# Output path of the last session tile and the timing of the session-input loads

A Trainium2 kernel in raw Bass, reviewed for correctness before it was run.

## The reference

~~~python
import numpy as np
import jax
import jax.numpy as jnp
def _softmax(x, axis=-1):
    return jax.nn.softmax(x, axis=axis)
def _gelu(x):
    return jax.nn.gelu(x, approximate=True)
def _silu(x):
    return jax.nn.silu(x)
def _sigmoid(x):
    return jax.nn.sigmoid(x)
def _layernorm(x, axis=-1, eps=1e-05):
    m = jnp.mean(x, axis=axis, keepdims=True)
    v = jnp.var(x, axis=axis, keepdims=True)
    return (x - m) / jnp.sqrt(v + eps)
def _scatter_add(tgt, idx, src, axis=0):
    return tgt.at[idx].add(src)
def _segment_sum(src, seg, n):
    return jax.ops.segment_sum(src, seg, n)
kernel_name = 'mk_rec_standalone_d1_rec_r8_397bb0'
def setup_inputs(seed: int=0):
    np.random.seed(seed)
    _w = jnp.asarray
    def _rec_inputs():
        import jax
        import jax.numpy as jnp
        _rk = jax.random.key(seed)
        r_items = jnp.stack([jax.random.randint(jax.random.fold_in(jax.random.fold_in(_rk, 1), 0), (2048,), 76, 99919, jnp.int32), jax.random.randint(jax.random.fold_in(jax.random.fold_in(_rk, 1), 1), (2048,), 55, 99454, jnp.int32), jax.random.randint(jax.random.fold_in(jax.random.fold_in(_rk, 1), 2), (2048,), 29, 99986, jnp.int32), jax.random.randint(jax.random.fold_in(jax.random.fold_in(_rk, 1), 3), (2048,), 67, 99935, jnp.int32), jax.random.randint(jax.random.fold_in(jax.random.fold_in(_rk, 1), 4), (2048,), 209, 99887, jnp.int32), jax.random.randint(jax.random.fold_in(jax.random.fold_in(_rk, 1), 5), (2048,), 176, 99942, jnp.int32), jax.random.randint(jax.random.fold_in(jax.random.fold_in(_rk, 1), 6), (2048,), 1, 99939, jnp.int32), jax.random.randint(jax.random.fold_in(jax.random.fold_in(_rk, 1), 7), (2048,), 31, 99945, jnp.int32), jax.random.randint(jax.random.fold_in(jax.random.fold_in(_rk, 1), 8), (2048,), 95, 99951, jnp.int32), jax.random.randint(jax.random.fold_in(jax.random.fold_in(_rk, 1), 9), (2048,), 13, 12482, jnp.int32), jax.random.randint(jax.random.fold_in(jax.random.fold_in(_rk, 1), 10), (2048,), 70, 99701, jnp.int32), jax.random.randint(jax.random.fold_in(jax.random.fold_in(_rk, 1), 11), (2048,), 146, 99964, jnp.int32), jax.random.randint(jax.random.fold_in(jax.random.fold_in(_rk, 1), 12), (2048,), 39, 12467, jnp.int32), jax.random.randint(jax.random.fold_in(jax.random.fold_in(_rk, 1), 13), (2048,), 6, 99887, jnp.int32), jax.random.randint(jax.random.fold_in(jax.random.fold_in(_rk, 1), 14), (2048,), 323, 99835, jnp.int32), jax.random.randint(jax.random.fold_in(jax.random.fold_in(_rk, 1), 15), (2048,), 131, 99917, jnp.int32), jax.random.randint(jax.random.fold_in(jax.random.fold_in(_rk, 1), 16), (2048,), 28, 99865, jnp.int32), jax.random.randint(jax.random.fold_in(jax.random.fold_in(_rk, 1), 17), (2048,), 20, 99962, jnp.int32), jax.random.randint(jax.random.fold_in(jax.random.fold_in(_rk, 1), 18), (2048,), 86, 99873, jnp.int32), jax.random.randint(jax.random.fold_in(jax.random.fold_in(_rk, 1), 19), (2048,), 18, 12488, jnp.int32), jax.random.randint(jax.random.fold_in(jax.random.fold_in(_rk, 1), 20), (2048,), 17, 99987, jnp.int32), jax.random.randint(jax.random.fold_in(jax.random.fold_in(_rk, 1), 21), (2048,), 231, 99946, jnp.int32), jax.random.randint(jax.random.fold_in(jax.random.fold_in(_rk, 1), 22), (2048,), 264, 99913, jnp.int32), jax.random.randint(jax.random.fold_in(jax.random.fold_in(_rk, 1), 23), (2048,), 32, 99861, jnp.int32), jax.random.randint(jax.random.fold_in(jax.random.fold_in(_rk, 1), 24), (2048,), 78, 99953, jnp.int32), jax.random.randint(jax.random.fold_in(jax.random.fold_in(_rk, 1), 25), (2048,), 90, 12459, jnp.int32), jax.random.randint(jax.random.fold_in(jax.random.fold_in(_rk, 1), 26), (2048,), 98, 99911, jnp.int32), jax.random.randint(jax.random.fold_in(jax.random.fold_in(_rk, 1), 27), (2048,), 104, 99805, jnp.int32), jax.random.randint(jax.random.fold_in(jax.random.fold_in(_rk, 1), 28), (2048,), 71, 99870, jnp.int32), jax.random.randint(jax.random.fold_in(jax.random.fold_in(_rk, 1), 29), (2048,), 185, 99594, jnp.int32), jax.random.randint(jax.random.fold_in(jax.random.fold_in(_rk, 1), 30), (2048,), 394, 99938, jnp.int32), jax.random.randint(jax.random.fold_in(jax.random.fold_in(_rk, 1), 31), (2048,), 116, 99794, jnp.int32), jax.random.randint(jax.random.fold_in(jax.random.fold_in(_rk, 1), 32), (2048,), 100, 99954, jnp.int32), jax.random.randint(jax.random.fold_in(jax.random.fold_in(_rk, 1), 33), (2048,), 17, 99946, jnp.int32), jax.random.randint(jax.random.fold_in(jax.random.fold_in(_rk, 1), 34), (2048,), 46, 99945, jnp.int32), jax.random.randint(jax.random.fold_in(jax.random.fold_in(_rk, 1), 35), (2048,), 19, 99949, jnp.int32), jax.random.randint(jax.random.fold_in(jax.random.fold_in(_rk, 1), 36), (2048,), 148, 99807, jnp.int32), jax.random.randint(jax.random.fold_in(jax.random.fold_in(_rk, 1), 37), (2048,), 64, 99906, jnp.int32), jax.random.randint(jax.random.fold_in(jax.random.fold_in(_rk, 1), 38), (2048,), 53, 99948, jnp.int32), jax.random.randint(jax.random.fold_in(jax.random.fold_in(_rk, 1), 39), (2048,), 14, 99978, jnp.int32), jax.random.randint(jax.random.fold_in(jax.random.fold_in(_rk, 1), 40), (2048,), 88, 99969, jnp.int32), jax.random.randint(jax.random.fold_in(jax.random.fold_in(_rk, 1), 41), (2048,), 1, 99884, jnp.int32), jax.random.randint(jax.random.fold_in(jax.random.fold_in(_rk, 1), 42), (2048,), 79, 99847, jnp.int32), jax.random.randint(jax.random.fold_in(jax.random.fold_in(_rk, 1), 43), (2048,), 45, 99942, jnp.int32), jax.random.randint(jax.random.fold_in(jax.random.fold_in(_rk, 1), 44), (2048,), 5, 12484, jnp.int32), jax.random.randint(jax.random.fold_in(jax.random.fold_in(_rk, 1), 45), (2048,), 213, 99855, jnp.int32), jax.random.randint(jax.random.fold_in(jax.random.fold_in(_rk, 1), 46), (2048,), 142, 99809, jnp.int32), jax.random.randint(jax.random.fold_in(jax.random.fold_in(_rk, 1), 47), (2048,), 62, 99821, jnp.int32), jax.random.randint(jax.random.fold_in(jax.random.fold_in(_rk, 1), 48), (2048,), 3, 99964, jnp.int32), jax.random.randint(jax.random.fold_in(jax.random.fold_in(_rk, 1), 49), (2048,), 82, 99919, jnp.int32)], axis=1)
        r_inputs = jnp.stack([jax.random.randint(jax.random.fold_in(jax.random.fold_in(_rk, 2), 0), (2048,), 55, 99965, jnp.int32), jax.random.randint(jax.random.fold_in(jax.random.fold_in(_rk, 2), 1), (2048,), 48, 12493, jnp.int32), jax.random.randint(jax.random.fold_in(jax.random.fold_in(_rk, 2), 2), (2048,), 149, 99818, jnp.int32), jax.random.randint(jax.random.fold_in(jax.random.fold_in(_rk, 2), 3), (2048,), 64, 99943, jnp.int32), jax.random.randint(jax.random.fold_in(jax.random.fold_in(_rk, 2), 4), (2048,), 83, 99948, jnp.int32), jax.random.randint(jax.random.fold_in(jax.random.fold_in(_rk, 2), 5), (2048,), 54, 99999, jnp.int32), jax.random.randint(jax.random.fold_in(jax.random.fold_in(_rk, 2), 6), (2048,), 215, 99939, jnp.int32), jax.random.randint(jax.random.fold_in(jax.random.fold_in(_rk, 2), 7), (2048,), 95, 99911, jnp.int32), jax.random.randint(jax.random.fold_in(jax.random.fold_in(_rk, 2), 8), (2048,), 33, 99809, jnp.int32), jax.random.randint(jax.random.fold_in(jax.random.fold_in(_rk, 2), 9), (2048,), 67, 99845, jnp.int32), jax.random.randint(jax.random.fold_in(jax.random.fold_in(_rk, 2), 10), (2048,), 35, 99948, jnp.int32), jax.random.randint(jax.random.fold_in(jax.random.fold_in(_rk, 2), 11), (2048,), 56, 99973, jnp.int32), jax.random.randint(jax.random.fold_in(jax.random.fold_in(_rk, 2), 12), (2048,), 30, 99941, jnp.int32), jax.random.randint(jax.random.fold_in(jax.random.fold_in(_rk, 2), 13), (2048,), 97, 99859, jnp.int32), jax.random.randint(jax.random.fold_in(jax.random.fold_in(_rk, 2), 14), (2048,), 23, 99998, jnp.int32), jax.random.randint(jax.random.fold_in(jax.random.fold_in(_rk, 2), 15), (2048,), 116, 99994, jnp.int32), jax.random.randint(jax.random.fold_in(jax.random.fold_in(_rk, 2), 16), (2048,), 148, 12495, jnp.int32), jax.random.randint(jax.random.fold_in(jax.random.fold_in(_rk, 2), 17), (2048,), 206, 99747, jnp.int32), jax.random.randint(jax.random.fold_in(jax.random.fold_in(_rk, 2), 18), (2048,), 37, 99628, jnp.int32), jax.random.randint(jax.random.fold_in(jax.random.fold_in(_rk, 2), 19), (2048,), 324, 12483, jnp.int32), jax.random.randint(jax.random.fold_in(jax.random.fold_in(_rk, 2), 20), (2048,), 89, 12495, jnp.int32), jax.random.randint(jax.random.fold_in(jax.random.fold_in(_rk, 2), 21), (2048,), 68, 99881, jnp.int32), jax.random.randint(jax.random.fold_in(jax.random.fold_in(_rk, 2), 22), (2048,), 2, 99711, jnp.int32), jax.random.randint(jax.random.fold_in(jax.random.fold_in(_rk, 2), 23), (2048,), 311, 99742, jnp.int32), jax.random.randint(jax.random.fold_in(jax.random.fold_in(_rk, 2), 24), (2048,), 53, 99950, jnp.int32), jax.random.randint(jax.random.fold_in(jax.random.fold_in(_rk, 2), 25), (2048,), 190, 99982, jnp.int32), jax.random.randint(jax.random.fold_in(jax.random.fold_in(_rk, 2), 26), (2048,), 216, 99910, jnp.int32), jax.random.randint(jax.random.fold_in(jax.random.fold_in(_rk, 2), 27), (2048,), 148, 99953, jnp.int32), jax.random.randint(jax.random.fold_in(jax.random.fold_in(_rk, 2), 28), (2048,), 137, 99935, jnp.int32), jax.random.randint(jax.random.fold_in(jax.random.fold_in(_rk, 2), 29), (2048,), 122, 12485, jnp.int32), jax.random.randint(jax.random.fold_in(jax.random.fold_in(_rk, 2), 30), (2048,), 8, 99927, jnp.int32), jax.random.randint(jax.random.fold_in(jax.random.fold_in(_rk, 2), 31), (2048,), 13, 99979, jnp.int32), jax.random.randint(jax.random.fold_in(jax.random.fold_in(_rk, 2), 32), (2048,), 120, 99930, jnp.int32), jax.random.randint(jax.random.fold_in(jax.random.fold_in(_rk, 2), 33), (2048,), 49, 99972, jnp.int32), jax.random.randint(jax.random.fold_in(jax.random.fold_in(_rk, 2), 34), (2048,), 134, 99879, jnp.int32), jax.random.randint(jax.random.fold_in(jax.random.fold_in(_rk, 2), 35), (2048,), 12, 99958, jnp.int32), jax.random.randint(jax.random.fold_in(jax.random.fold_in(_rk, 2), 36), (2048,), 168, 12497, jnp.int32), jax.random.randint(jax.random.fold_in(jax.random.fold_in(_rk, 2), 37), (2048,), 57, 99894, jnp.int32), jax.random.randint(jax.random.fold_in(jax.random.fold_in(_rk, 2), 38), (2048,), 231, 99987, jnp.int32), jax.random.randint(jax.random.fold_in(jax.random.fold_in(_rk, 2), 39), (2048,), 35, 99956, jnp.int32), jax.random.randint(jax.random.fold_in(jax.random.fold_in(_rk, 2), 40), (2048,), 23, 12490, jnp.int32), jax.random.randint(jax.random.fold_in(jax.random.fold_in(_rk, 2), 41), (2048,), 114, 99951, jnp.int32), jax.random.randint(jax.random.fold_in(jax.random.fold_in(_rk, 2), 42), (2048,), 0, 99894, jnp.int32), jax.random.randint(jax.random.fold_in(jax.random.fold_in(_rk, 2), 43), (2048,), 158, 99699, jnp.int32), jax.random.randint(jax.random.fold_in(jax.random.fold_in(_rk, 2), 44), (2048,), 28, 99839, jnp.int32), jax.random.randint(jax.random.fold_in(jax.random.fold_in(_rk, 2), 45), (2048,), 5, 99956, jnp.int32), jax.random.randint(jax.random.fold_in(jax.random.fold_in(_rk, 2), 46), (2048,), 69, 99986, jnp.int32), jax.random.randint(jax.random.fold_in(jax.random.fold_in(_rk, 2), 47), (2048,), 4, 99981, jnp.int32), jax.random.randint(jax.random.fold_in(jax.random.fold_in(_rk, 2), 48), (2048,), 55, 99931, jnp.int32), jax.random.randint(jax.random.fold_in(jax.random.fold_in(_rk, 2), 49), (2048,), 82, 99978, jnp.int32)], axis=1)
        r_alias_inputs = jax.random.randint(jax.random.fold_in(_rk, 3), (2048, 50), 0, 50, jnp.int32)
        return (r_items, r_inputs, r_alias_inputs)
    r_items, r_inputs, r_alias_inputs = _rec_inputs()
    def _L0_rec_setup():
        import jax, jax.numpy as jnp
        import numpy as np
        N = 12500
        D = 128
        B = 1024
        L = 50
        NNZ = 200000
        LAYERS = 2
        W_K = 12.0
        EPS = 1e-12
        def _l2norm(x):
            n = jnp.sqrt(jnp.sum(x * x, axis=-1, keepdims=True))
            return x / jnp.maximum(n, EPS)
        key = jax.random.key(seed)
        ks = jax.random.split(key, 12)
        stdv = 1.0 / np.sqrt(D)
        u = lambda k, shape: jax.random.uniform(k, shape, jnp.float32, -stdv, stdv)
        inp = {'items': jax.random.randint(ks[0], (B, L), 0, N), 'inputs': jax.random.randint(ks[1], (B, L), 0, N), 'alias_inputs': jax.random.randint(ks[2], (B, L), 0, L), 'adj_row': jnp.sort(jax.random.randint(ks[3], (NNZ,), 0, N)), 'adj_col': jax.random.randint(ks[4], (NNZ,), 0, N), 'adj_val': jax.random.uniform(ks[5], (NNZ,), jnp.float32), 'E': u(ks[6], (N, D)), 'pos_emb': u(ks[7], (L, D)), 'w1': u(ks[8], (2 * D, D)), 'w2': u(ks[9], (D, 1)), 'glu1_w': u(ks[10], (D, D)), 'glu1_b': jnp.zeros((D,), jnp.float32), 'glu2_w': u(ks[11], (D, D))}
        return inp
    _L0_rec_all = _L0_rec_setup()
    _L0_rec_in = {k: v for k, v in _L0_rec_all.items() if k in ('adj_row', 'adj_col', 'adj_val', 'E', 'pos_emb', 'w1', 'w2', 'glu1_w', 'glu1_b', 'glu2_w')}
    del _L0_rec_all
    return {'r_items': r_items, 'r_inputs': r_inputs, 'r_alias_inputs': r_alias_inputs, 'L0_rec_adj_row': _L0_rec_in['adj_row'], 'L0_rec_adj_col': _L0_rec_in['adj_col'], 'L0_rec_adj_val': _L0_rec_in['adj_val'], 'L0_rec_E': _L0_rec_in['E'], 'L0_rec_pos_emb': _L0_rec_in['pos_emb'], 'L0_rec_w1': _L0_rec_in['w1'], 'L0_rec_w2': _L0_rec_in['w2'], 'L0_rec_glu1_w': _L0_rec_in['glu1_w'], 'L0_rec_glu1_b': _L0_rec_in['glu1_b'], 'L0_rec_glu2_w': _L0_rec_in['glu2_w']}
def reference(r_items, r_inputs, r_alias_inputs, L0_rec_adj_row, L0_rec_adj_col, L0_rec_adj_val, L0_rec_E, L0_rec_pos_emb, L0_rec_w1, L0_rec_w2, L0_rec_glu1_w, L0_rec_glu1_b, L0_rec_glu2_w):
    import jax
    import jax.numpy as jnp
    def _L0_rec_ref(items, inputs, alias_inputs, adj_row, adj_col, adj_val, E, pos_emb, w1, w2, glu1_w, glu1_b, glu2_w):
        import jax, jax.numpy as jnp
        import numpy as np
        N = 12500
        D = 128
        B = 1024
        L = 50
        NNZ = 200000
        LAYERS = 2
        W_K = 12.0
        EPS = 1e-12
        def _l2norm(x):
            n = jnp.sqrt(jnp.sum(x * x, axis=-1, keepdims=True))
            return x / jnp.maximum(n, EPS)
        def spmm(h):
            return jax.ops.segment_sum(adj_val[:, None] * h[adj_col], adj_row, num_segments=N)
        h = E
        acc = E
        for _ in range(LAYERS):
            h = _l2norm(spmm(h))
            acc = acc + h
        graph_item_embs = acc / (LAYERS + 1)
        hidden = graph_item_embs[items]
        seq_hidden = jnp.take_along_axis(hidden, alias_inputs[..., None], axis=1)
        mask = (inputs != 0).astype(seq_hidden.dtype)[..., None]
        hs = jnp.sum(seq_hidden * mask, axis=1) / jnp.sum(mask, axis=1)
        pos = jnp.flip(pos_emb, axis=0)
        pos_b = jnp.broadcast_to(pos[None], (seq_hidden.shape[0], L, D))
        nh = jnp.tanh(jnp.concatenate([pos_b, seq_hidden], axis=-1) @ w1)
        nh = jax.nn.sigmoid(nh @ glu1_w.T + glu1_b + (hs @ glu2_w.T)[:, None, :])
        beta = nh @ w2 * mask
        sess_emb = jnp.sum(beta * seq_hidden, axis=1)
        select = W_K * _l2norm(sess_emb)
        scores = select @ _l2norm(graph_item_embs).T
        return scores
    y = _L0_rec_ref(r_items, r_inputs, r_alias_inputs, L0_rec_adj_row, L0_rec_adj_col, L0_rec_adj_val, L0_rec_E, L0_rec_pos_emb, L0_rec_w1, L0_rec_w2, L0_rec_glu1_w, L0_rec_glu1_b, L0_rec_glu2_w)
    return y
_drawn_inputs = setup_inputs
def setup_inputs(seed=0):
    import zlib
    import numpy as np
    out = dict(_drawn_inputs(seed))
    spreads = {'L0_rec_glu1_b': (0.0, 0.8)}
    factors = {'L0_rec_pos_emb': 8.0,
     'L0_rec_w1': 7.893,
     'L0_rec_w2': 5.146,
     'L0_rec_glu1_w': 6.606,
     'L0_rec_glu2_w': 26.914}
    for name, (base, spread) in spreads.items():
        noise = np.random.default_rng([zlib.crc32(name.encode()), seed]).standard_normal(out[name].shape)
        drawn = base * np.exp(spread * noise) if base else spread * noise
        out[name] = jnp.asarray(drawn.astype(out[name].dtype))
    for name, factor in factors.items():
        out[name] = (out[name] * factor).astype(out[name].dtype)
    return out
~~~

## The kernel before

This version passed the check below.

Parts that the change does not touch are left out, as marked.

~~~python
from contextlib import ExitStack
import concourse.bass as bass
from concourse import mybir
F32 = mybir.dt.float32
I32 = mybir.dt.int32
U32 = mybir.dt.uint32
ALU = mybir.AluOpType
ACT = mybir.ActivationFunctionType
AX_X = mybir.AxisListType.X
P = 128
EPS = 1e-12
W_K = 12.0
LAYERS = 2
FAR = 1e10
def build(nc, items, inputs, alias, adj_row, adj_col, adj_val, E, pos_emb, w1, w2,
          glu1_w, glu1_b, glu2_w, out):
    N, D = E.shape
    S, L = items.shape
    NNZ = adj_row.shape[0]
    assert D == P and S % P == 0 and L <= P
    TG = 8
    EG = TG * P
    NG = -(-NNZ // EG)
    HG = NG // 2
    TAIL = NNZ - (NG - 1) * EG
    TAIL_T = -(-TAIL // P)
    assert NG == 2 * HG and HG <= P
    NT = -(-N // P)
    NQ = -(-NT // 4)
    NP_ = NT * P
    LAST_T = N - (NT - 1) * P
    assert NT <= L * 2
    MG = 4 * P * NNZ // N // EG
    NM = NG // MG
    LATE = 2
    assert 4 * P == 1 << ((4 * P).bit_length() - 1) and 4 * P % MG == 0
    assert MG == TG == 8 and NM == NQ - 1 and NG - NM * MG == 4
    Q0, Q1 = NM - 1, NM
    def quad(q):
        return min(4, NT - 4 * q)
    T = S // P
    CH = [list(range(4 * c, min(4 * c + 4, L))) for c in range(-(-L // 4))]
    NC = len(CH)
    assert T % 2 == 0 and NC % 2 == 1
    IDX_L = 5
    IDX_C = L // IDX_L
    IDX_U = T // MG
    assert T % MG == 0 and IDX_C * IDX_U < NM
    SC = 500
    NS = N // SC
    BC = 3
    NB = -(-NS // BC)
    assert NS * SC == N and NS % 2 == 1 and NB % 2 == 1
    SCORE_AT = 4
    h1_dram = nc.dram_tensor("h1_rows", (NP_, D), F32).ap()
    graph_dram = nc.dram_tensor("graph_rows", (NP_, 2 * D), F32).ap()
    with ExitStack() as ctx:
        def sb(name, shape, dt=F32):
            return ctx.enter_context(nc.sbuf_tensor(name, shape, dt))
        def sem(name):
            return ctx.enter_context(nc.semaphore(name))
        sumT = sb("sumT", [P, N + P])
        seq0 = sb("seq0", [P, L * 2 * D])
        seq1 = sb("seq1", [P, L * 2 * D])
        seq = [x[:, :].rearrange("p (l d) -> p l d", l=L) for x in (seq0, seq1)]
        h1_rows = seq0[:, 0:NT * D].rearrange("p (t d) -> p t d", d=D)
        base_rows = seq1[:, 0:NT * D].rearrange("p (t d) -> p t d", d=D)
        def raw(n, dt=F32):
            v = seq0[0:HG, 2 * EG * n:2 * EG * (n + 1)]
            return (v if dt is F32 else v.bitcast(dt)).rearrange("g (h n) -> g h n", h=2)
        row_i, col_i, val_f = raw(0, I32), raw(1, I32), raw(2)
        row_f, tmp_f, col_f = raw(3), raw(4), raw(5)
        work = sb("work", [P, 3 * TG * NG + 2 * TG * D])
        table = work[:, 0:3 * TG * NG].rearrange("p (q g) -> p q g", g=NG)
        gath = work[:, 3 * TG * NG:].rearrange("p (s j d) -> p s j d", s=2, j=TG)
        nh = work[:, 0:NC * 4 * P].rearrange("p (c n) -> p c n", c=NC)
        onehot_b = sb("onehot", [P, TG * P])
        onehot = onehot_b[:, :].rearrange("p (j r) -> p j r", j=TG)
        two = onehot_b[:, :].rearrange("p (s n) -> p s n", s=2)
        stage_b = sb("stage", [P, 2 * BC * SC])
        stage = stage_b[:, :].rearrange("p (s n) -> p s n", s=2)
        items_i = stage_b[:, 0:T * L].bitcast(I32)
        alias_i = stage_b[:, T * L:2 * T * L].bitcast(I32)
        inputs_i = stage_b[:, 2 * T * L:3 * T * L].bitcast(I32)
        pick = stage_b[:, 3 * T * L:3 * T * L + IDX_L * L].rearrange("p (l m) -> p l m", l=IDX_L)
        gn_rows = stage_b[:, 0:4 * D].rearrange("p (j d) -> p j d", j=4)
        gn_T = stage_b[:, 4 * D:8 * D]
        g1_out = stage_b[:, 8 * D:12 * D].rearrange("p (j d) -> p j d", j=4)
        item_idx = sb("item_idx", [P, (T + 1) * L], U32)
        mask = sb("mask", [P, T * L])
        ident = sb("ident", [P, P])
        glu1T = sb("glu1T", [P, D])
        glu2T = sb("glu2T", [P, D])
        posT = sb("posT", [P, L])
        w2c = sb("w2c", [P, 1])
        b1c = sb("b1c", [P, 1])
        hs_acc = sb("hs_acc", [P, 4, D])
        sess_acc = sb("sess_acc", [P, 4, D])
        hsT = sb("hsT", [P, P])
        qT = sb("qT", [P, P])
        sessT = sb("sessT", [P, 2, P])
        rcnt3 = sb("rcnt3", [P, T])
        bm = sb("bm", [P, 2, 4])
        small = sb("small", [P, 8])
        square_dump = sb("square_dump", [P, D])
        h_sq, h_norm, h_inv, g_sq, g_norm, g_inv, g_scale = (sb("row_" + x, [P, 4]) for x in (
            "h_sq", "h_norm", "h_inv", "g_sq", "g_norm", "g_inv", "g_scale"))
        idx_l = sb("idx_l", [P, 2, IDX_L])
        idx_slot = sb("idx_slot", [P, 2, TG], U32)
# ... lines 110 to 121 left out
        bank = [ctx.enter_context(nc.psum_tensor(f"bank{b}", [P, 512], F32)) for b in range(8)]
# ... lines 123 to 139 left out
        s_window = sem("s_window")
        s_group = sem("s_group")
        s_sorted = sem("s_sorted")
        s_quadT = sem("s_quadT")
        s_zero = sem("s_zero")
        s_rowT = sem("s_rowT")
        s_ssq, s_norm, s_inv = sem("s_ssq"), sem("s_norm"), sem("s_inv")
        s_rows = sem("s_rows")
        s_h1 = sem("s_h1")
        s_gsq, s_gnorm, s_ginv = sem("s_gsq"), sem("s_gnorm"), sem("s_ginv")
        s_gn = sem("s_gn")
        s_gt, s_gtc = sem("s_gt"), sem("s_gtc")
        s_gcol = sem("s_gcol")
        s_g1, s_g1c = sem("s_g1"), sem("s_g1c")
        s_gst = sem("s_gst")
        s_gr = sem("s_gr")
        s_sidx_pad = sem("s_sidx_pad")
        s_sidx = sem("s_sidx")
        s_land = [[sem(f"s_land{i}_{c}") for c in range(NC)] for i in range(2)]
        s_g1t = sem("s_g1t")
        s_tanh = sem("s_tanh")
        s_mm2, s_qadd, s_sig = sem("s_mm2"), sem("s_qadd"), sem("s_sig")
        s_beta = sem("s_beta")
        s_free = sem("s_free")
        s_link, s_dec, s_pick = sem("s_link"), sem("s_dec"), sem("s_pick")
        s_bm, s_hsum, s_hred, s_sred = (sem(x) for x in ("s_bm", "s_hsum", "s_hred", "s_sred"))
        s_hs, s_hst, s_hsT, s_q, s_qT = (sem(x) for x in ("s_hs", "s_hst", "s_hsT", "s_q", "s_qT"))
        s_n2, s_nn, s_scale = sem("s_n2"), sem("s_nn"), sem("s_scale")
        s_sess, s_sesst, s_sessT = sem("s_sess"), sem("s_sesst"), sem("s_sessT")
        s_score = sem("s_score")
        s_scored = sem("s_scored")
        s_pool, s_sp = sem("s_pool"), sem("s_sp")
        s_out = [sem("s_out0"), sem("s_out1")]
        def edges(x, half):
            if half == 0:
                return x[0:HG * EG].rearrange("(g n) -> g n", n=EG)
            return x[HG * EG:(NG - 1) * EG].rearrange("(g n) -> g n", n=EG)
        def by_tile(x):
            return x.rearrange("(p t) l -> p (t l)", t=T)
        graph_v = graph_dram.rearrange("(t p) c -> p t c", p=P)
        h1_v = h1_dram.rearrange("(t p) c -> p t c", p=P)
        out_v = out.rearrange("(p t) n -> p t n", t=T)
        def landed(layer, i, slot, j):
            per_layer = HG - (slot == 1 and j >= TAIL_T)
            return i * 16 + 16 * (1 + layer * per_layer)
        def macro(m, body, layer, beside):
            for k in range(MG):
                body(m * MG + k, m * (MG // 2) + k // 2, k % 2, TG)
                beside(k)
        def layer_steps(eng, layer, body, ordered, one, finish, after, closing, index=None, masks=None, start=0):
            def nothing(k):
                pass
            def finish_beside(q):
                def beside(k):
                    if k in after:
                        with eng.If_eq(ordered, one):
                            for part, at in enumerate(after):
                                if at == k:
                                    finish(q, part, q * MG + (layer * NG + MG + LATE))
                return beside
            def finish_whole(q, groups):
                for part in range(len(after)):
                    finish(q, part, layer * NG + groups)
            with eng.Fori(start, MG // 2) as i:
                body(i * 2, i, 0, TG)
                body(i * 2 + 1, i, 1, TG)
            first = 1
            if index is not None:
                masks()
                with eng.Fori(0, IDX_C) as c:
                    with eng.Fori(0, IDX_U) as u:
                        q = c * IDX_U + u
                        side = finish_beside(q)
                        macro(q + 1, index(c, u), layer, side)
                first += IDX_C * IDX_U
            with eng.Fori(first, NM) as m:
                macro(m, body, layer, finish_beside(m - 1))
            for g in range(NM * MG, NG):
                body(g, g // 2, g % 2, TG if g < NG - 1 else TAIL_T)
                parts = closing.get(g - NM * MG, [])
                if parts:
                    with eng.If_eq(ordered, one):
                        for q, part in parts:
                            finish(q, part, layer * NG + (NM * MG + LATE if q < NM else NG))
            with eng.If_lt(ordered, one):
                with eng.Fori(0, NM) as q:
                    finish_whole(q, NG)
                finish_whole(NM, NG)
        def session_steps(step, eng):
            for s in range(4):
                step(s, s % 2, s // 2)
            with eng.Fori(2, T // 2) as v:
                step(v * 2, 0, v)
                step(v * 2 + 1, 1, v)
            for s in range(T, T + 3):
                step(s, s % 2, s // 2)
        def have(s, back):
            return not isinstance(s, int) or 0 <= s - back < T
        def lagged(par, c, lag):
            if c >= lag:
                return 1, 1 - par, c - lag
            return 2, par, c - lag + NC
        def score_slot(par, half, c):
            if c >= SCORE_AT:
                k = 2 * (c - SCORE_AT)
                return 2, par, half - 1, [k, k + 1]
            k = 2 * (c - SCORE_AT + NC)
            return 3, 1 - par, half - 2 + par, [x for x in (k, k + 1) if x < NS]
        block = ctx.enter_context(nc.Block())
        @block.sync
        def _(sp):
            for x, dst, s in ((adj_col, col_i, s_col), (adj_row, row_i, s_row), (adj_val, val_f, s_val)):
                sp.dma_start(dst[:, 0, :], edges(x, 0)).then_inc(s, 16)
                if x is adj_col:
                    sp.wait_ge(s_pad, 3)
                sp.dma_start(dst[0:HG - 1, 1, :], edges(x, 1)).then_inc(s, 16)
                sp.dma_start(dst[HG - 1:HG, 1, 0:TAIL],
                             x[(NG - 1) * EG:NNZ].rearrange("(g n) -> g n", g=1)).then_inc(s, 16)
            for dst, src in ((w1a, w1[0:D, :]), (w1b, w1[D:2 * D, :]), (pos_sb[0:L, :], pos_emb),
                             (glu1_sb, glu1_w), (glu2_sb, glu2_w), (w2c[:, :], w2),
                             (b1c[:, :], glu1_b.rearrange("(p o) -> p o", o=1))):
                sp.dma_start(dst, src).then_inc(s_w, 16)
            for dst, src in ((items_i, items), (alias_i, alias), (inputs_i, inputs)):
                sp.dma_start(dst, by_tile(src)).then_inc(s_sess_in, 16)
            sp.wait_ge(s_pad, 4)
            sp.dma_start(base_rows[:, 0:NT - 1, :],
                         E[0:(NT - 1) * P, :].rearrange("(t p) d -> p t d", p=P)).then_inc(s_base, 16)
            sp.dma_start(base_rows[0:LAST_T, NT - 1, :], E[(NT - 1) * P:N, :]).then_inc(s_base, 16)
            for q in range(NQ):
                sp.wait_ge(s_rows, q + 1)
                sp.dma_start(h1_v[:, 4 * q:4 * q + quad(q), :],
                             h1_rows[:, 4 * q:4 * q + quad(q), :]).then_inc(s_h1, 16)
            for q in range(NQ):
                t0, t1 = 4 * q, 4 * q + quad(q)
                sp.wait_ge(s_rows, NQ + q + 1)
                sp.dma_start(graph_v[:, t0:t1, 0:D], base_rows[:, t0:t1, :]).then_inc(s_gr, 16)
                sp.wait_ge(s_g1c, q + 1)
                sp.dma_start(graph_v[:, t0:t1, D:2 * D], g1_out[:, 0:quad(q), :]).then_inc(s_gst, 16)
            def store_tile(u, par):
                for j in range(NB):
                    end = min(BC * (j + 1), NS)
                    sp.wait_ge(s_scored, u * NS + end)
                    sp.sem_inc(s_sp, 1)
                    slot = (par + j) % 2
                    sp.dma_start(out_v[:, bass.ds(u, 1), BC * SC * j:SC * end],
                                 stage[:, slot:slot + 1, 0:SC * end - BC * SC * j]).then_inc(s_out[slot], 16)
            with sp.Fori(0, T // 2) as v:
                store_tile(v * 2, 0)
                store_tile(v * 2 + 1, 1)
            sp.wait_ge(s_out[0], 16 * (T * NB // 2))
            sp.wait_ge(s_out[1], 16 * (T * NB // 2))
        @block.gpsimd
        def _(pool):
            nc.gpsimd.iota(iota[:, :], [[1, P]], base=0, channel_multiplier=0,
                           allow_small_or_imprecise_dtypes=True).then_inc(s_const, 1)
            nc.gpsimd.iota(ident[:, :], [[1, P]], base=0, channel_multiplier=-1,
                           allow_small_or_imprecise_dtypes=True).then_inc(s_const, 1)
            pool.wait_ge(s_const, 2)
            nc.gpsimd.tensor_scalar(ident[:, :], ident[:, :], 0.0, None, ALU.is_equal).then_inc(s_const, 1)
            pool.wait_ge(s_const, 3)
            nc.gpsimd.iota(onehot_b[:, 0:NG].bitcast(I32), [[4 * P // MG, NG]], base=0, channel_multiplier=0,
                           allow_small_or_imprecise_dtypes=True).then_inc(s_const, 1)
            nc.gpsimd.memset(item_idx[:, T * L:(T + 1) * L], 0).then_inc(s_sidx_pad, 1)
            nc.gpsimd.memset(sumT[:, :], 0.0).then_inc(s_zero, 1)
            for layer in range(LAYERS):
                src = E if layer == 0 else h1_dram
                if layer == 1:
                    pool.wait_ge(s_h1, 16 * NQ)
                def gather(g, i, slot, tiles):
                    pool.wait_ge(s_gidx, g + (layer * NG + 1))
                    pool.sem_inc(s_pool, 1)
                    for j in range(tiles):
                        nc.gpsimd.indirect_dma_start(
                            out=gath[:, slot, j, :], out_offset=None, in_=src,
                            in_offset=bass.IndirectOffsetOnAxis(ap=idx_slot[:, slot, j:j + 1], axis=0),
                        ).then_inc(s_gath[slot][j], 16)
                with pool.Fori(0, NG // 2 - 1) as i:
                    gather(i * 2, i, 0, TG)
                    gather(i * 2 + 1, i, 1, TG)
# ... lines 319 to 322 left out
            def step(s, par, half):
                if not have(s, 0):
                    return
                pool.wait_ge(s_sidx, s + 1)
# ... lines 327 to 338 left out
        def _(act):
# ... lines 340 to 373 left out
            for layer in range(LAYERS):
                def stage_group(g, i, slot, tiles):
                    act.wait_ge(s_group, g + (layer * NG + 1))
                    stage_indices(g, slot)
                    stage_edges(g, slot)
                def finish(q, part, base):
                    n = q + layer * NQ
                    w = quad(q) if isinstance(q, int) else 4
                    if part == 0:
                        act.wait_ge(s_rowT, n + 1)
# ... lines 384 to 389 left out
                    elif part == 1:
# ... lines 391 to 397 left out
                        nc.scalar.activation(g_norm[:, 0:w], g_sq[:, 0:w], ACT.Sqrt).then_inc(s_gnorm, 1)
                    else:
                        act.wait_ge(s_gt, q + 1)
                        nc.scalar.copy(gn_T[:, 0:w * P], bank[2][:, 0:w * P]).then_inc(s_gtc, 1)
                layer_steps(act, layer, stage_group, ordered, one, finish, (4,) if layer == 0 else (4, 5, 7),
                            {3: [(Q0, 0), (Q1, 0)] if layer == 0 else
                                [(Q0, 0), (Q0, 1), (Q1, 0), (Q0, 2), (Q1, 1), (Q1, 2)]}, start=1 - layer)
            act.wait_ge(s_sidx_pad, 1)
            nc.scalar.copy(sess_idx[:, 0, :], item_idx[:, 0:L]).then_inc(s_sidx, 1)
            def step(s, par, half):
                if have(s, 0):
                    nc.scalar.copy(sess_idx[:, 1 - par, :],
                                   item_idx[:, bass.ds(s * L + L, L)]).then_inc(s_sidx, 1)
                for c in range(NC):
                    if c == 1 and have(s, 1):
                        act.wait_ge(s_q, s)
                        nc.scalar.activation(qT[:, :], bank[7][:, P:2 * P], ACT.Identity,
                                             bias=b1c[:, 0:1]).then_inc(s_qT, 1)
                    back, tp, ch = lagged(par, c, 1)
                    if have(s, back):
                        w = len(CH[ch]) * P
                        b = (par + c) % 2
                        act.wait_ge(s_qadd, s * NC + (c - NC))
                        nc.scalar.activation(two[:, b, 0:w], two[:, b, 0:w], ACT.Sigmoid).then_inc(s_sig, 1)
                    back, tp, uh, ks = score_slot(par, half, c)
                    if have(s, back):
                        for k in ks:
                            j = k // BC
                            if k == 0:
                                act.wait_ge(s_scale, s - 1)
                            if k == BC * j:
                                n2 = (NB * tp + j) // 2
                                if not (isinstance(s, int) and uh * NB + n2 == 0):
                                    act.wait_ge(s_out[(tp + j) % 2], uh * (16 * NB) + 16 * n2)
                            act.wait_ge(s_score, s * NS + (k + 1 - back * NS))
                            nc.scalar.activation(
                                stage[:, (tp + j) % 2, (k - BC * j) * SC:(k - BC * j + 1) * SC],
                                bank[5 + k % 2][:, 0:SC], ACT.Copy,
                                scale=small[:, 4 + tp:5 + tp]).then_inc(s_scored, 1)
                    if c == 0 and have(s, 1):
                        act.wait_ge(s_hst, s)
                        nc.scalar.copy(hsT[:, :], bank[7][:, 0:P]).then_inc(s_hsT, 1)
                    if c == 2 and have(s, 2):
                        act.wait_ge(s_n2, s - 1)
                        nc.scalar.activation(small[:, 1:2], small[:, 0:1], ACT.Sqrt).then_inc(s_nn, 1)
                    if c == 3 and have(s, 2):
                        act.wait_ge(s_sesst, s - 1)
                        nc.scalar.copy(sessT[:, par, :], bank[7][:, 2 * P:3 * P]).then_inc(s_sessT, 1)
                    if have(s, 0):
                        act.wait_ge(s_g1t, s * NC + (c + 1))
                        if have(s, 1):
                            act.wait_ge(s_mm2, s * NC + (c + 1 - NC))
                        for i, l in enumerate(CH[c]):
                            last = nc.scalar.activation(nh[:, c, i * P:(i + 1) * P],
                                                        bank[(par + c) % 2][:, i * P:(i + 1) * P], ACT.Tanh,
                                                        bias=posT[:, L - 1 - l:L - l])
                        last.then_inc(s_tanh, 1)
            session_steps(step, act)
        @block.vector
        def _(dve):
            last = slice((HG - 1) // 32 * 32, HG)
            nc.vector.memset(row_i[last, 1, :], N).then_inc(s_pad, 1)
            nc.vector.memset(col_i[last, 1, :], 0).then_inc(s_pad, 1)
            nc.vector.memset(val_f[last, 1, :], 0.0).then_inc(s_pad, 1)
            nc.vector.memset(base_rows[:, NT - 1, :], 0.0).then_inc(s_pad, 1)
            chain = [0]
            def link(ins):
                chain[0] += 1
                ins.then_inc(s_link, 1)
                dve.wait_ge(s_link, chain[0])
            nc.vector.memset(small[:, 7:8], 0.0).then_inc(s_group, 2)
            nc.vector.memset(small[:, 6:7], 0.0).then_inc(s_gst, 16)
            dve.wait_ge(s_col, 48)
            link(nc.vector.tensor_scalar(tmp_f, col_i, 0.0, float(N), ALU.is_lt, ALU.mult))
            link(nc.vector.tensor_tensor(col_f, tmp_f, col_i, ALU.add))
            nc.vector.tensor_scalar(col_f, col_f, 0.0, float(N - 1), ALU.max, ALU.min).then_inc(s_colf, 1)
            dve.wait_ge(s_row, 48)
            link(nc.vector.tensor_scalar(tmp_f, row_i, 0.0, None, ALU.is_lt))
# ... lines 476 to 479 left out
            first, span = sched_f[:, :, 1], sched_f[:, :, 0]
            link(nc.vector.tensor_reduce(first, row_f, AX_X, ALU.min))
            link(nc.vector.tensor_scalar(first, first, float(N), None, ALU.min))
            for h in range(2):
                nc.vector.tensor_scalar(row_f[:, h, :], row_f[:, h, :], sched_f[:, h, 1:2], None,
# ... lines 485 to 499 left out
            link(nc.vector.tensor_tensor(in_order, first_rows, bound[:, 0:NG - LATE], ALU.is_ge))
            nc.vector.tensor_reduce(sorted_i, in_order, AX_X, ALU.min).then_inc(s_sorted, 1)
            dve.wait_ge(s_sorted, 1)
            ordered = dve.alloc_register("dve_ordered")
# ... lines 504 to 525 left out
            def layer_group(layer, beside=None):
                def add_group(g, i, slot, tiles):
# ... lines 528 to 530 left out
                    dve.reg_load(window, sched[0:1, bass.ds(g * 2 + 1, 1)])
                    if beside is not None:
                        beside(g)
                    add_window()
                    with dve.If_lt(one, n_rounds):
                        with dve.Fori(1, n_rounds):
                            dve.reg_add(steps, steps, 1)
                            nc.vector.tensor_scalar(edge_slot[:, slot, 0:TG], edge_slot[:, slot, 0:TG],
                                                    float(P), None, ALU.subtract).then_inc(s_dec, 1)
                            dve.reg_add(window, window, P)
                            dve.reg_alu(window, window, N, ALU.min)
                            dve.wait_ge(s_dec, steps)
                            place(slot, tiles)
                            add_window()
                    nc.vector.memset(small[:, 7:8], 0.0).then_inc(s_group, 1)
                return add_group
            def item_indices(n, at, t_at):
                lane, neg = idx_l[:, 0, :], idx_l[:, 1, :]
                nc.vector.tensor_tensor(
                    pick, alias_i[:, bass.ds(at, IDX_L)].unsqueeze(2).broadcast_to([P, IDX_L, L]),
                    iota[:, 0:L].unsqueeze(1).broadcast_to([P, IDX_L, L]), ALU.is_equal).then_inc(s_pick, 1)
                dve.wait_ge(s_pick, n * 5 + 1)
                nc.vector.tensor_tensor(
                    pick, pick, items_i[:, bass.ds(t_at, L)].unsqueeze(1).broadcast_to([P, IDX_L, L]),
                    ALU.mult).then_inc(s_pick, 1)
                dve.wait_ge(s_pick, n * 5 + 2)
# ... lines 557 to 562 left out
                nc.vector.tensor_scalar(item_idx[:, bass.ds(at, IDX_L)], lane, 0.0, float(N - 1),
                                        ALU.max, ALU.min)
            def finish_steps(layer):
                def finish(q, part, base):
                    n = q + layer * NQ
                    w = quad(q) if isinstance(q, int) else 4
                    columns = sumT[:, bass.ds(q * (4 * P), w * P)]
                    if part == 0:
                        dve.wait_ge(s_group, base + 2)
                        nc.vector.tensor_scalar(quadT[:, 0:w * P], columns, 1.0, None, ALU.mult).then_inc(s_quadT, 1)
                        if layer == 0:
                            dve.wait_ge(s_quadT, n + 1)
                            nc.vector.tensor_scalar(columns.rearrange("p (j r) -> p j r", j=w),
                                                    iota[:, :].unsqueeze(1).broadcast_to([P, w, P]), 0.0, None,
                                                    ALU.mult).then_inc(s_zero, 1)
                        return
                    if part == 1:
                        dve.wait_ge(s_norm, n + 1)
                        nc.vector.tensor_scalar(h_norm[:, 0:w], h_norm[:, 0:w], EPS, None, ALU.max).then_inc(s_inv, 1)
                        h1_quad = seq0[:, bass.ds(q * (4 * D), w * D)]
                        base_quad = seq1[:, bass.ds(q * (4 * D), w * D)]
                        if layer == 1:
# ... lines 585 to 588 left out
                        if layer == 0:
                            last = nc.vector.tensor_tensor(h1_quad.rearrange("p (j d) -> p j d", j=w),
                                                           bank[1][:, 0:w * D].rearrange("p (j d) -> p j d", j=w),
                                                           h_inv[:, 0:w].unsqueeze(2).broadcast_to([P, w, D]), ALU.mult)
                        else:
                            for j in range(w):
                                x = seq1[:, bass.ds(q * (4 * D) + j * D, D)]
# ... lines 596 to 599 left out
                    elif part == 2:
# ... lines 601 to 608 left out
                        nc.vector.tensor_tensor(gn_rows[:, 0:w, :],
                                                seq1[:, bass.ds(q * (4 * D), w * D)].rearrange("p (j d) -> p j d", j=w),
                                                g_inv[:, 0:w].unsqueeze(2).broadcast_to([P, w, D]),
                                                ALU.mult).then_inc(s_gn, 1)
                    else:
                        dve.wait_ge(s_gtc, q + 1)
                        nc.vector.tensor_scalar(columns, gn_T[:, 0:w * P], 1.0, None, ALU.mult).then_inc(s_gcol, 1)
                        dve.wait_ge(s_g1, q + 1)
                        dve.wait_ge(s_gst, q * 16 + 16)
                        nc.vector.tensor_tensor(g1_out[:, 0:w, :],
                                                bank[3][:, 0:w * D].rearrange("p (j d) -> p j d", j=w),
                                                g_scale[:, 0:w].unsqueeze(2).broadcast_to([P, w, D]),
                                                ALU.mult).then_inc(s_g1c, 1)
                return finish
# ... lines 623 to 644 left out
            def step(s, par, half):
                own = seq[par]
                def weigh(c):
                    back, tp, ch = lagged(par, c, 2)
                    m = s * NC + (c - 2 - NC)
                    n = len(CH[ch])
                    l0 = CH[ch][0]
                    dve.wait_ge(s_beta, m + 1)
                    nc.vector.tensor_tensor(bm[:, ch % 2, 0:n], bank[4][:, tp * 64 + l0:tp * 64 + l0 + n],
                                            mask[:, bass.ds(s * L + (l0 - back * L), n)],
                                            ALU.mult).then_inc(s_bm, 1)
                    if not (isinstance(m, int) and m == 0):
                        dve.wait_ge(s_free, m)
                    dve.wait_ge(s_bm, m + 1)
                    for i, l in enumerate(CH[ch]):
                        acc, w = sess_acc[:, i, :], bm[:, ch % 2, i:i + 1]
                        if ch == 0:
                            last = nc.vector.tensor_scalar(acc, seq[tp][:, l, 0:D], w, None, ALU.mult)
                        else:
                            last = nc.vector.scalar_tensor_tensor(out=acc, in0=seq[tp][:, l, 0:D], scalar=w,
                                                                  in1=acc, op0=ALU.mult, op1=ALU.add)
                    last.then_inc(s_free, 1)
                for c in range(NC):
                    back, tp, ch = lagged(par, c, 1)
                    if have(s, back):
                        n = len(CH[ch])
                        m = s * NC + (c - 1 - NC)
                        slot = (par + c) % 2
                        dve.wait_ge(s_mm2, m + 1)
                        if ch == 0:
                            dve.wait_ge(s_qT, s)
                        if not (isinstance(m, int) and m < 2):
                            dve.wait_ge(s_beta, m - 1)
                        nc.vector.tensor_tensor(
                            two[:, slot, 0:n * P].rearrange("p (i b) -> p i b", i=n),
                            bank[2 + slot][:, 0:n * P].rearrange("p (i b) -> p i b", i=n),
                            qT[:, :].unsqueeze(1).broadcast_to([P, n, P]), ALU.add).then_inc(s_qadd, 1)
                    if c == 3 and have(s, 2):
                        dve.wait_ge(s_nn, s - 1)
                        nc.vector.tensor_scalar(small[:, 2:3], small[:, 1:2], (LAYERS + 1) * EPS, None,
# ... lines 685 to 690 left out
                    if have(s, 0):
                        full = 16 * len(CH[c])
                        dve.wait_ge(s_land[par][c], half * full + full)
                        if not (isinstance(s, int) and s == 0 and c == 0):
                            dve.wait_ge(s_hsum, s * NC + c)
                        for i, l in enumerate(CH[c]):
                            acc, mk = hs_acc[:, i, :], mask[:, bass.ds(s * L + l, 1)]
                            if c == 0:
                                last = nc.vector.tensor_scalar(acc, own[:, l, 0:D], mk, None, ALU.mult)
                            else:
                                last = nc.vector.scalar_tensor_tensor(out=acc, in0=own[:, l, 0:D], scalar=mk,
                                                                      in1=acc, op0=ALU.mult, op1=ALU.add)
                        last.then_inc(s_hsum, 1)
                    if c == NC - 1 and have(s, 0):
                        dve.wait_ge(s_hsum, s * NC + NC)
                        if have(s, 1):
# ... lines 707 to 712 left out
                    if have(s, lagged(par, c, 2)[0]):
                        weigh(c)
                    if c == 1 and have(s, 2):
                        row = sessT[:, par, :]
                        dve.wait_ge(s_free, s * NC - NC)
# ... lines 718 to 725 left out
        def _(pe):
# ... lines 727 to 762 left out
            for layer in range(LAYERS):
                def sum_group(g, i, slot, tiles):
# ... lines 765 to 771 left out
                    last.then_inc(s_window, 1)
                    with pe.If_lt(one, n_rounds):
                        with pe.Fori(1, n_rounds):
                            pe.reg_add(rounds, rounds, 1)
                            pe.wait_ge(s_onehot, rounds)
# ... lines 777 to 780 left out
                def finish(q, part, base):
                    w = quad(q) if isinstance(q, int) else 4
                    if part == 0:
                        pe.wait_ge(s_quadT, q + (layer * NQ + 1))
# ... lines 785 to 788 left out
                    elif part == 1:
# ... lines 790 to 792 left out
                        last.then_inc(s_gt, 1)
                    else:
                        pe.wait_ge(s_gtc, q + 1)
                        for j in range(w):
                            last = nc.tensor.matmul(bank[3][:, j * D:(j + 1) * D], gn_T[:, j * P:(j + 1) * P],
                                                    w1b, start=True, stop=True)
                        last.then_inc(s_g1, 1)
                layer_steps(pe, layer, sum_group, ordered, one, finish, (2,) if layer == 0 else (2, 5, 6),
                            {2: [(Q0, 0)], 3: [(Q1, 0)] if layer == 0 else
                                [(Q1, 0), (Q0, 1), (Q0, 2), (Q1, 1), (Q1, 2)]})
            def step(s, par, half):
                def score(c, which):
                    back, tp, uh, ks = score_slot(par, half, c)
                    if not have(s, back) or which >= len(ks):
                        return
                    k = ks[which]
                    if k == 0:
                        pe.wait_ge(s_sessT, s - 1)
                    if not (isinstance(s, int) and s - back == 0 and k < 2):
                        pe.wait_ge(s_scored, s * NS + (max(k - 1, 0) - back * NS))
                    nc.tensor.matmul(bank[5 + k % 2][:, 0:SC], sessT[:, tp, :], sumT[:, k * SC:(k + 1) * SC],
                                     start=True, stop=True).then_inc(s_score, 1)
                if isinstance(s, int) and s == 2:
# ... lines 816 to 862 left out
_INS = ['r_items', 'r_inputs', 'r_alias_inputs', 'L0_rec_adj_row', 'L0_rec_adj_col', 'L0_rec_adj_val', 'L0_rec_E',
        'L0_rec_pos_emb', 'L0_rec_w1', 'L0_rec_w2', 'L0_rec_glu1_w', 'L0_rec_glu1_b', 'L0_rec_glu2_w']
def kernel(**inputs):
# ... lines 866 to 871 left out
    for name in _INS:
        a = _np.ascontiguousarray(inputs[name])
        arrays[f"in_{name}_dram"] = a
        args.append(nc.dram_tensor(f"in_{name}_dram", a.shape, _mybir.dt.from_np(a.dtype), kind="ExternalInput").ap())
    shape = (inputs['r_items'].shape[0], inputs['L0_rec_E'].shape[0])
    args.append(nc.dram_tensor("out_0_dram", shape, _mybir.dt.float32, kind="ExternalOutput").ap())
# ... lines 878 to 881 left out
~~~

## The change

The last session tile's scores get their own full-width landing area in `seq0`, which is idle by then. ScalarE can drain the final 25 score chunks without waiting for the two-slot `stage` ring to be stored. The sync engine peels the last tile out of its store loop, writes it straight from `last_scores`, and counts those stores on a new semaphore, `s_last`. The session index loads and the load of E into `base_rows` are also held back until two edge groups have been summed, so that they do not compete with the start of the graph phase.

~~~diff
--- before.py
+++ after.py
@@ -49,9 +49,9 @@
     SC = 500
     NS = N // SC
     BC = 3
     NB = -(-NS // BC)
-    assert NS * SC == N and NS % 2 == 1 and NB % 2 == 1
+    assert N <= L * 2 * D and NS * SC == N and NS % 2 == 1 and NB % 2 == 1
     SCORE_AT = 4
     h1_dram = nc.dram_tensor("h1_rows", (NP_, D), F32).ap()
     graph_dram = nc.dram_tensor("graph_rows", (NP_, 2 * D), F32).ap()
     with ExitStack() as ctx:
@@ -78,8 +78,9 @@
         onehot = onehot_b[:, :].rearrange("p (j r) -> p j r", j=TG)
         two = onehot_b[:, :].rearrange("p (s n) -> p s n", s=2)
         stage_b = sb("stage", [P, 2 * BC * SC])
         stage = stage_b[:, :].rearrange("p (s n) -> p s n", s=2)
+        last_scores = seq0[:, 0:N]
         items_i = stage_b[:, 0:T * L].bitcast(I32)
         alias_i = stage_b[:, T * L:2 * T * L].bitcast(I32)
         inputs_i = stage_b[:, 2 * T * L:3 * T * L].bitcast(I32)
         pick = stage_b[:, 3 * T * L:3 * T * L + IDX_L * L].rearrange("p (l m) -> p l m", l=IDX_L)
@@ -169,8 +170,9 @@
         s_score = sem("s_score")
         s_scored = sem("s_scored")
         s_pool, s_sp = sem("s_pool"), sem("s_sp")
         s_out = [sem("s_out0"), sem("s_out1")]
+        s_last = sem("s_last")
         def edges(x, half):
             if half == 0:
                 return x[0:HG * EG].rearrange("(g n) -> g n", n=EG)
             return x[HG * EG:(NG - 1) * EG].rearrange("(g n) -> g n", n=EG)
@@ -258,8 +260,9 @@
             for dst, src in ((w1a, w1[0:D, :]), (w1b, w1[D:2 * D, :]), (pos_sb[0:L, :], pos_emb),
                              (glu1_sb, glu1_w), (glu2_sb, glu2_w), (w2c[:, :], w2),
                              (b1c[:, :], glu1_b.rearrange("(p o) -> p o", o=1))):
                 sp.dma_start(dst, src).then_inc(s_w, 16)
+            sp.wait_ge(s_group, 4)
             for dst, src in ((items_i, items), (alias_i, alias), (inputs_i, inputs)):
                 sp.dma_start(dst, by_tile(src)).then_inc(s_sess_in, 16)
             sp.wait_ge(s_pad, 4)
             sp.dma_start(base_rows[:, 0:NT - 1, :],
@@ -282,13 +285,20 @@
                     sp.sem_inc(s_sp, 1)
                     slot = (par + j) % 2
                     sp.dma_start(out_v[:, bass.ds(u, 1), BC * SC * j:SC * end],
                                  stage[:, slot:slot + 1, 0:SC * end - BC * SC * j]).then_inc(s_out[slot], 16)
-            with sp.Fori(0, T // 2) as v:
+            with sp.Fori(0, T // 2 - 1) as v:
                 store_tile(v * 2, 0)
                 store_tile(v * 2 + 1, 1)
-            sp.wait_ge(s_out[0], 16 * (T * NB // 2))
-            sp.wait_ge(s_out[1], 16 * (T * NB // 2))
+            store_tile(T - 2, 0)
+            for j in range(NB):
+                end = min(BC * (j + 1), NS)
+                sp.wait_ge(s_scored, (T - 1) * NS + end)
+                sp.dma_start(out_v[:, T - 1:T, BC * SC * j:SC * end],
+                             last_scores[:, BC * SC * j:SC * end].unsqueeze(1)).then_inc(s_last, 16)
+            sp.wait_ge(s_out[0], 16 * ((T - 1) * NB - (T - 1) * NB // 2))
+            sp.wait_ge(s_out[1], 16 * ((T - 1) * NB // 2))
+            sp.wait_ge(s_last, 16 * NB)
         @block.gpsimd
         def _(pool):
             nc.gpsimd.iota(iota[:, :], [[1, P]], base=0, channel_multiplier=0,
                            allow_small_or_imprecise_dtypes=True).then_inc(s_const, 1)
@@ -424,14 +434,16 @@
                         for k in ks:
                             j = k // BC
                             if k == 0:
                                 act.wait_ge(s_scale, s - 1)
-                            if k == BC * j:
+                            last = isinstance(s, int) and s - back == T - 1
+                            if k == BC * j and not last:
                                 n2 = (NB * tp + j) // 2
                                 if not (isinstance(s, int) and uh * NB + n2 == 0):
                                     act.wait_ge(s_out[(tp + j) % 2], uh * (16 * NB) + 16 * n2)
                             act.wait_ge(s_score, s * NS + (k + 1 - back * NS))
                             nc.scalar.activation(
+                                last_scores[:, k * SC:(k + 1) * SC] if last else
                                 stage[:, (tp + j) % 2, (k - BC * j) * SC:(k - BC * j + 1) * SC],
                                 bank[5 + k % 2][:, 0:SC], ACT.Copy,
                                 scale=small[:, 4 + tp:5 + tp]).then_inc(s_scored, 1)
                     if c == 0 and have(s, 1):
~~~

## The check

The check is the build for the chip, then a run in the instruction-level simulator with its race detector on. The run must end, and the outputs must be finite and agree with the reference within bounds. The ways it can end:

A. it passes
B. a data race: two accesses to the same memory (SBUF, PSUM or DRAM) that nothing orders, a PSUM bank conflict among them
C. a semaphore race: a wait that different increments can meet, or an increment or clear that is not ordered with a wait and can change what the wait sees
D. deadlock or hang: instructions wait on each other for ever, whether the build finds the cycle, the simulator stops, or the run times out
E. NaN or inf turns up in an output or on the way
F. wrong values: finite, but they differ from the reference by more than the check allows
G. a read of memory that was never written or still holds another tile's data, or an access out of bounds
H. the build refuses the kernel: no space, an operand or instruction that the hardware rules do not allow, or a check of the builder such as low-precision accumulation
I. the chip stops the program with an error

## The review, before the run

Sizes: S=2048, T=16, L=50, NC=13, N=12500, SC=500, NS=25, BC=3, NB=9. `seq0` has 50·256 = 12800 columns, so `seq0[:, 0:N]` fits and the new assert holds.

**Reuse of `seq0` (highest risk).** Tile 15 is odd and lives in `seq1`; the last owner of `seq0` is tile 14.
- Gathers: Pool's step returns on `if not have(s, 0)`, so tile 14's gather is the last write into `seq0`. DVE waits for it on `s_land[0][c]`.
- PE reads tile 14 in step 14. ACT's tanh waits on `s_g1t` for each of those chunks, long before step 17.
- DVE's hidden-sum reads are in step 14.
- DVE's `weigh` lags by two chunks. Tile 14 is read through step 16, c=0 and 1 (`back` 2, `tp` 0). From step 16, c=2 on, `tp` is 1.
- ACT's first write to `last_scores` is step 17, c=4, k=0, after `s_score`. That score matmul waits on `s_sessT`, which follows `s_sesst` and DVE's session result. Before forming the result DVE waits `dve.wait_ge(s_free, s * NC - NC)`, which is 208 at step 17 and covers every weigh of tiles 0 to 15. The chain is closed.
- The earlier aliases of `seq0` (raw edges, `h1_rows`) ended before the session phase.

**Selecting the last tile.** `s - back == T - 1` is true only in step 17 for c≥4 (k=0..17) and in step 18 for c≤3 (k=18..24). These are Python integers. In the `Fori` body `isinstance` gives False, and the largest tile scored there is 13. The local `last` is reassigned before `last.then_inc(s_tanh, 1)`, so the name does no harm.

**`stage` ring.** Tile 14 still waits on `s_out` with `uh`=7. The base is 7·144, which is 63 completions per slot from tiles 0 to 13. SP stores those in 7 loop trips plus `store_tile(T - 2, 0)`, so every such wait is met.

**Final waits.** Tile 14 adds 5 stores on slot 0 and 4 on slot 1, giving 68 and 67. The code waits for 16·(135−67) = 16·68 and 16·67. `s_last` receives nine increments of 16 and is waited on for 144. Several stores share it in flight, but only the full total is awaited. The Trainium skill's DMA page says that partial counts prove nothing and that the full count does, so this is sound.

**Last stores.** Each waits on `s_scored` ≥ 375+`end`; ACT increments it once per chunk in order, up to 400. Source `[P,1,n]` matches `out_v[:, T-1:T, …]`; the final chunk is columns 12000 to 12500. Output regions are disjoint. Omitting the `s_sp` increment matches other unrolled stores, such as the `h1_v` ones.

**Score PSUM.** Banks 5 and 6 keep the `s_scored`/`s_score` handshake; dropping ACT's `s_out` wait does not weaken it.

**`sp.wait_ge(s_group, 4)`.** DVE adds 2 with a memset, then 1 per group, so 4 is reached after groups 0 and 1. All increments come from DVE in order. Edge and weight loads precede the wait on SP. `base_rows` enters the visible layer code only in layer 1, and layer 0's `finish` runs beside later groups. `masks()` runs after the first eight groups, when `s_group` is 10. The h1 stores also come later. No cycle appears.

**Least trust.** The prelude lines of ACT, PE and DVE are not shown. If one of them waited on `s_sess_in` or `s_base` before group 1, the new wait would deadlock. The `masks` callback and the layer-1 use of the base rows argue against that.

Numerics are unchanged: the same copy and scale, to another fp32 destination. The added semaphore leaves the visible count below the 256 on the core, of which some are reserved.

Chances: A 92%, B 2.5%, C 1%, D 2.5%, E 0.3%, F 0.7%, G 0.4%, H 0.5%, I 0.1%.

Forecast: A

## The result

The version passed the check.

## Which parts matter

Each of these was run through the same check:

- the change without its part at lines 262 to 262 (from `for dst, src in ((items_i, items), (alias_i, alias), (inputs_i, inputs`) of the kernel before: passed the check
- the change without its part at lines 286 to 290 (from `with sp.Fori(0, T // 2) as v:`) of the kernel before: gave wrong values ("output 0 (2048, 12500): relative error 3.490e-01 (under 2e-2 is asked for); farthest at (1807, 12499): 1.3446826934814453 for -11.887996673583984")

## Why

The version passed the check with the race detector on.

**Reuse of `seq0`.** `last_scores = seq0[:, 0:N]` takes 12,500 of the 12,800 columns that tile 14 used.
- `last = isinstance(s, int) and s - back == T - 1` is true only for tile 15: in step 17 from c=4, and in step 18 for c=0 to 3. Steps 4 to 15 run inside the `Fori`, where `isinstance` gives False. They score at most tile 13, so False is right there.
- Tile 15's rows are in `seq1`, and Pool's `if not have(s, 0)` stops any later gather into `seq0`.
- DVE last reads tile 14 in `weigh` at step 16, c=0 and 1. That brings `s_free` to 195.
- In step 17 DVE waits `dve.wait_ge(s_free, s * NC - NC)`, which is 208. The session row that follows reaches ACT as `s_sesst`, PE as `s_sessT`, and ACT again as `s_score`. Only then does ACT write `last_scores`.

The slip to avoid here is giving the area to a tile scored earlier, such as tile 13. Step 15 starts scoring tile 13 while `weigh` is still reading tile 14's rows in `seq0`. Not run.

**Writer and storer must move together.** The run without the new store code decides this. There ACT writes tile 15 to `seq0`, but `store_tile` still sends `stage`. The farthest element is row 1807 = 112·16 + 15. By `"(p t) n -> p t n"` that row belongs to tile 15.

Nothing writes `stage` after tile 14. Counting slots, column 12499 comes from slot 1, where tile 14's chunk 21 was left. The values are finite but stale. One wrong tile in 16, filled with unrelated scores of like size, gives about sqrt(2/16) = 0.354. The report says 3.490e-01.

**Counts.** Tiles 0 to 13 make 63 stores per slot, and tile 14 adds 5 and 4. The new waits ask for 16·68 on `s_out[0]` and 16·67 on `s_out[1]`. Had the old `16 * (T * NB // 2)` stayed beside the peeled store, SP would have waited for 72 stores per slot for ever (not run).

Tile 14's own ring waits ask for at most 67 stores on slot 0 and 66 on slot 1. Each of those stores needs chunks that ACT has already drained by then.

**Final stores.** `sp.wait_ge(s_scored, (T - 1) * NS + end)` holds each store until its chunks are written, and `last_scores` has a separate range per chunk. So the drain needs no handshake back to ACT. `s_last` is read only at its full total of 16·9.

**The wait on `s_group`.** DVE starts it at 2 and adds 1 per group, so `sp.wait_ge(s_group, 4)` opens after groups 0 and 1. The edge and weight loads stand before it in SP's code. The version passes with this wait and also without it, so it neither closes a race that the detector reports nor causes a hang.

**Not settled.** No run separates the choice of `seq0` from another free area. None leaves out ACT's half, the assert, or the final waits alone. No run shows whether the change saves time. The step from the reported error to "only tile 15 is wrong" is arithmetic on two printed numbers.

## On a chip

The pass says nothing about speed, and no timing on a chip is shown. For the final wait, the Trainium skill's page "DMA: Bandwidth & Descriptors" says that a semaphore shared by DMAs in flight proves nothing at partial counts; the code waits on `s_last` only for all nine stores, so that hazard should not carry over. The order of accesses to `seq0` rests on semaphores in the code, not on simulated durations.

## The review in hindsight

The review forecast A and was right. What decided it was the chain for `seq0`, from tile 14's last `weigh` in step 16 through `s_free` ≥ 208 to the first write, together with the recount of 68 and 67 stores.

Its least trusted place, a hidden prelude wait that could deadlock against `s_group`, proved harmless: the version ends with that wait in place. The run without it shows that the wait was not needed to pass the check either. The review did not say what happens if only one of the two engines moves to the new area; that is no error, but the run with the store part left out shows it to be the sensitive point. No step of the review needs correcting.

## What to carry to other kernels

When one trip of a pipelined loop is sent to a different buffer, check that writer and reader switch on the same trip: here a run with only the writer moved gave finite, wrong values, which by the code are stale ones in that tile. Recount every closing semaphore wait when a trip is peeled, per slot, because an odd number of pieces splits unevenly. When an idle buffer is borrowed, find its last reader under the loop's lag and follow the waits from there to the first new write.
